# A change to a kernel

A Trainium2 kernel in raw Bass. Each change is traced through the code before it is run; then its result is given, and at the end why.

## The inputs

The reference program's inputs, by name, type and shape:

~~~text
x: float32 [8, 256, 128]
ctx_1024: float32 [8, 1601, 128]
mask_SxS2_fk0: float32 [256, 1601]
g_xattn: float32 [1]
g_ffn: float32 [1]
L0_xattn_Wq: float32 [128, 128]
L0_xattn_bq: float32 [128]
L0_xattn_Wk: float32 [128, 128]
L0_xattn_bk: float32 [128]
L0_xattn_Wv: float32 [128, 128]
L0_xattn_bv: float32 [128]
L0_xattn_Wo: float32 [128, 128]
L0_xattn_bo: float32 [128]
L0_ffn_W_fc: float32 [512, 128]
L0_ffn_b_fc: float32 [512]
L0_ffn_A_fc: float32 [16, 128]
L0_ffn_B_fc: float32 [512, 16]
L0_ffn_W_proj: float32 [128, 512]
L0_ffn_b_proj: float32 [128]
L0_ffn_A_proj: float32 [16, 512]
L0_ffn_B_proj: float32 [128, 16]
~~~

## The kernel

This version passes the check below. Parts that the changes do not touch are left out, as marked.

~~~python
import concourse.bass as bass
from concourse import mybir
from contextlib import ExitStack
def flamingo_block(nc, io):
    fp32, bf16, i32 = mybir.dt.float32, mybir.dt.bfloat16, mybir.dt.int32
    ALU = mybir.AluOpType
    ACT = mybir.ActivationFunctionType
    AX = mybir.AxisListType
    B, S, D = io["x"].shape
    KEYS = io["ctx_1024"].shape[1]
    F = io["L0_ffn_W_fc"].shape[0]
    RANK = io["L0_ffn_A_fc"].shape[0]
    P = 128
    NH, HD = 16, D // 16
    HG = 4
    G = NH // HG
    QT = S // P
    KT = -(-KEYS // P)
    TAIL = KEYS - (KT - 1) * P
    BANK = 512
    HALF = (KEYS + 1) // 2
    PARTS = 3
# ... lines 23 to 25 left out
    TR = TERMS * HD
    XR = 2 * PARTS
    KR = XR + TR
    FC = F // P
# ... lines 30 to 32 left out
    PLAIN_TOP = 1024.0
    EPS = 1e-5
    QMAX = 127.0
# ... lines 36 to 41 stand in the diff
    def settled(eng, sem_, value):
        eng.wait_ge(sem_, value)
        eng.sem_inc(passed, 1)
    def cuts(width):
        return [(a, min(a + BANK, width)) for a in range(0, width, BANK)]
    with ExitStack() as ctx:
        def sb(name, shape, dt):
            return ctx.enter_context(nc.sbuf_tensor(name, shape, dt))
        def sem(name):
            return ctx.enter_context(nc.semaphore(name))
        ps = ctx.enter_context(nc.psum_tensor("ps", [P, 8, BANK], fp32))
# ... lines 53 to 66 stand in the diff
        b_qk = sb("b_qk", [P, 3], fp32)
        bv_all = sb("bv_all", [P, D], fp32)
        w_o = sb("w_o", [P, G, D], fp32)
# ... lines 70 to 78 stand in the diff
        rng = sb("rng", [P, 4], fp32)
        stat_t = sb("stat_t", [PARTS, 1], fp32)
        stat_d = sb("stat_d", [PARTS, PARTS], fp32)
        allstat = sb("allstat", [P, PARTS], fp32)
        plain = sb("plain", [P, 1], fp32)
        general_i = sb("general_i", [1, 1], i32)
        half_neg = sb("half_neg", [P, B * QT], fp32)
# ... lines 86 to 90 left out
        mx_neg = sb("mx_neg", [P, 2, HG * QT], fp32)
        mx_res = sb("mx_res", [P, 2, HG * QT], fp32)
        mx_bf = sb("mx_bf", [P, 2, HG * QT, PARTS], bf16)
        w_fcT = sb("w_fcT", [P, F], fp32)
# ... lines 95 to 108 stand in the diff
        k_full = pt_flat[:, 0:2 * KEYS].rearrange("p (b k) -> p b k", b=2)
        qn = ot_flat[:, 0:TOK].rearrange("p (t d) -> p t d", d=D)
        qc = ot_flat[:, TOK:2 * TOK].rearrange("p (t d) -> p t d", d=D)
        qsq = ot_flat[:, 2 * TOK:3 * TOK].rearrange("p (t d) -> p t d", d=D)
# ... lines 113 to 118 left out
        mT_res = k_op[:, m_off + 2 * KT * S:m_off + 4 * KT * S].bitcast(fp32)
        mask0 = v_in[:, :, :].rearrange("p t d -> p (t d)")[:, 0:KEYS]
        m0_off = m_off + 4 * KT * S
# ... lines 122 to 127 stand in the diff
        wf_b = v_op[:, 3, 0:4, :, :].rearrange("p t h c -> p (t h c)")
        wf_r = v_in[:, 0:4, :].rearrange("p t d -> p (t d)")
        wp_r = v_in[:, 4:8, :].rearrange("p t d -> p (t d)")
        inv_s = sb("inv_s", [P, 4], fp32)
        a_fc = sb("a_fc", [RANK, D], fp32)
        bl_fc = sb("bl_fc", [P, FC, RANK], fp32)
        a_pj = v_op[0:RANK, 0, 4:8, :, :].rearrange("p t h c -> p (t h c)")
# ... lines 135 to 146 stand in the diff
        passed = sem("passed")
        x_loaded = sem("x_loaded")
        proj_loaded = sem("proj_loaded")
        mask_loaded = sem("mask_loaded")
        ffn_loaded = sem("ffn_loaded")
        wo_loaded = sem("wo_loaded")
        consts = sem("consts")
# ... lines 154 to 160 left out
        xnT_sb = sem("xnT_sb")
# ... lines 162 to 166 left out
        mT_ps = sem("mT_ps")
        mT_sb = sem("mT_sb")
        mT_split = sem("mT_split")
        m0_split = sem("m0_split")
        ext_in = sem("ext_in")
        ext_flag = sem("ext_flag")
        ext_out = sem("ext_out")
        stat_ready = sem("stat_ready")
        stat_ps = sem("stat_ps")
        stat_diag = sem("stat_diag")
        stat_bc = sem("stat_bc")
        flag_ready = sem("flag_ready")
        wq_ready = sem("wq_ready")
# ... lines 180 to 182 left out
        weff_sb = sem("weff_sb")
        v_op_set = sem("v_op_set")
        ctx_loaded = [sem(f"ctx_loaded{p}") for p in range(2)]
        kv_stored = [sem(f"kv_stored{p}") for p in range(2)]
        ctxT_ps = sem("ctxT_ps")
# ... lines 188 to 191 left out
        v_ev = sem("v_ev")
        k_split = sem("k_split")
        kq_loaded = [sem(f"kq_loaded{g}") for g in range(G)]
        v_loaded = sem("v_loaded")
        v_op_ready = sem("v_op_ready")
# ... lines 197 to 202 left out
        s2_ready = sem("s2_ready")
        exp_done = sem("exp_done")
        pv_done = sem("pv_done")
# ... lines 206 to 217 stand in the diff
        h_sb = sem("h_sb")
        out_ps = sem("out_ps")
        out_ready = sem("out_ready")
        out_stored = [sem(f"out_stored{p}") for p in range(2)]
        block = ctx.enter_context(nc.Block())
        TT = (KT + 3) // 4
        CH = cuts(KEYS)
# ... lines 225 to 227 left out
        def _(sp):
            sp.dma_start(x_sb[:, :, :], io["x"].rearrange("b (t p) d -> p (b t) d", p=P)).then_inc(x_loaded, 16)
# ... lines 230 to 233 left out
            sp.dma_start(bv_all[:, :], io["L0_xattn_bv"].rearrange("(a d) -> a d", a=1).to_broadcast([P, D])).then_inc(proj_loaded, 16)
            sp.dma_start(mask_q[:, :, :], io["mask_SxS2_fk0"].rearrange("(t p) k -> p t k", p=P)).then_inc(mask_loaded, 16)
            sp.dma_start(mask0[:, :], io["mask_SxS2_fk0"][0:1, :].to_broadcast([P, KEYS])).then_inc(mask_loaded, 16)
            sp.wait_ge(wq_ready, 1)
            for j in range(HG):
                sp.dma_start(w_o[32 * j:32 * j + HD, :, :],
                             io["L0_xattn_Wo"].rearrange("(g j d) n -> j d g n", g=G, j=HG)[j]).then_inc(wo_loaded, 16)
            sp.dma_start(w_o[HD:HD + 1, 0, :], io["L0_xattn_bo"].rearrange("(a d) -> a d", a=1)).then_inc(wo_loaded, 16)
            sp.wait_ge(m0_split, 1)
            for a in range(PARTS):
                sp.dma_start(ext[PARTS + a:PARTS + a + 1, :], m0_hi[0:1, a * KEYS:(a + 1) * KEYS]).then_inc(ext_in, 16)
# ... lines 245 to 249 left out
            def load_ctx(b, p):
                full = (KT - 1) * P
                sp.dma_start(ctx_in[:, p, 0:KT - 1, :],
                             io["ctx_1024"][b, 0:full, :].rearrange("(t p) d -> p t d", p=P)).then_inc(ctx_loaded[p], 16)
                sp.dma_start(ctx_in[0:TAIL, p, KT - 1, :], io["ctx_1024"][b, full:KEYS, :]).then_inc(ctx_loaded[p], 16)
            def store_kv(b, p):
                for a in range(PARTS):
# ... lines 257 to 280 stand in the diff
                    sp.dma_start(kv_k[XR + HD * r0:XR + HD * (r0 + np_), g, :, :],
                                 k_scr[b, h0:h0 + HG, 0:np_, :, :].rearrange("h a d k -> (a d) h k")).then_inc(kq_loaded[g], 16)
                src = q_scr[h0:h0 + HG, :, :, bass.ds(b * S, S)].rearrange("h t d s -> (t d) h s")
                sp.dma_start(q1_op[XR:KR, g, :, :], src).then_inc(kq_loaded[g], 16)
                sp.dma_start(q2_op[XR:KR, g, :].rearrange("r (h s) -> r h s", h=HG), src).then_inc(kq_loaded[g], 16)
# ... lines 286 to 306 stand in the diff
        @block.gpsimd
        def _(pool):
            n = [0]
            def link(ins):
                n[0] += 1
                ins.then_inc(pool_chain, 1)
                pool.wait_ge(pool_chain, n[0])
# ... lines 314 to 317 left out
            nc.gpsimd.tensor_copy(identb[:, :], ident[:, :]).then_inc(consts, 1)
            link(nc.gpsimd.memset(sel[:, :], 0.0))
            nc.gpsimd.affine_select(out=sel[:, :].rearrange("p (j r) -> p j r", j=HG), in_=sel[:, :].rearrange("p (j r) -> p j r", j=HG),
                                    compare_op=ALU.not_equal, fill=1.0, base=-HD,
                                    pattern=[[-32, HG], [0, 32]], channel_multiplier=1).then_inc(consts, 1)
            link(nc.gpsimd.memset(ones_m[:, :], 0.0))
# ... lines 324 to 330 stand in the diff
            nc.gpsimd.tensor_tensor(ln_rstd[:, :], ln_var[:, :], half_neg[:, :], ALU.pow).then_inc(rstd_ready, 1)
            for t0, t1 in ((0, KT - 1), (KT - 1, KT)):
                rows = P if t0 == 0 else TAIL
# ... lines 334 to 336 left out
                    pool.wait_ge(mT_sb, KT)
                link(nc.gpsimd.tensor_copy(maskT[0:rows, t0:t1, 0, :], full))
                link(nc.gpsimd.tensor_tensor(res, full, maskT[0:rows, t0:t1, 0, :], ALU.subtract))
# ... lines 340 to 346 stand in the diff
            def spread_v(b, g):
                src = v_in[:, :, HD * HG * g:HD * HG * (g + 1)].rearrange("p t (h d) -> p t h d", h=HG)
                nc.gpsimd.tensor_copy(v_op[:, g, 0:KT - 1, :, 0:HD], src[:, 0:KT - 1])
                nc.gpsimd.tensor_copy(v_op[0:TAIL, g, KT - 1, :, 0:HD], src[0:TAIL, KT - 1]).then_inc(v_op_ready, 1)
            def split_max(u, par):
                settled(pool, mx_ready, u + 1)
                nc.gpsimd.tensor_copy(mx_bf[:, par, :, 0], mx_neg[:, par, :]).then_inc(mx_split, 1)
                pool.wait_ge(mx_split, 4 * u + 1)
                nc.gpsimd.tensor_tensor(mx_res[:, par, :], mx_neg[:, par, :], mx_bf[:, par, :, 0], ALU.subtract).then_inc(mx_split, 1)
                settled(pool, mx_split, 4 * u + 2)
# ... lines 357 to 363 stand in the diff
                split_max(nxt, (g + 1) % 2)
                if g == G - 1:
# ... lines 366 to 371 left out
            with pool.Fori(0, B - 1) as i:
                for g in range(G):
# ... lines 374 to 387 stand in the diff
            act.dma_start(wp_in, io["L0_ffn_W_proj"]).then_inc(ffn_loaded, 16)
            act.dma_start(gates[:, 0:1], io["g_xattn"].rearrange("(a d) -> a d", a=1).to_broadcast([P, 1])).then_inc(ffn_loaded, 16)
            act.dma_start(gates[:, 1:2], io["g_ffn"].rearrange("(a d) -> a d", a=1).to_broadcast([P, 1])).then_inc(ffn_loaded, 16)
# ... lines 391 to 396 left out
            act.dma_start(b_pj[:, :], io["L0_ffn_b_proj"].rearrange("(a d) -> a d", a=1).to_broadcast([P, D])).then_inc(ffn_loaded, 16)
            act.wait_ge(ffn_loaded, 160)
            act.activation(tgates[:, :], gates[:, :], ACT.Tanh).then_inc(act_chain, 1)
# ... lines 400 to 402 left out
            nc.scalar.mul(blT_pj[:, :], bank(6)[0:RANK, 0:D], 2.0).then_inc(lora_sb, 1)
            for c in range(4):
                act.wait_ge(xnT_ps, c + 1)
                act.activation(xnT[:, c * BANK:(c + 1) * BANK], bank(c), ACT.Copy).then_inc(xnT_sb, 1)
# ... lines 407 to 414 left out
            for t in range(KT):
                r = key_rows(t)
                act.wait_ge(mT_ps, t + 1)
                act.activation(mT_full[0:r, t * S:(t + 1) * S], bank(4 + t % 2)[0:r, 0:S], ACT.Copy).then_inc(mT_sb, 1)
            act.wait_ge(weff_ps, 1)
            act.activation(w_fcT[:, :], bank(6), ACT.Copy).then_inc(weff_sb, 1)
            act.wait_ge(weff_ps, 2)
            act.activation(w_pjT[:, :, :].rearrange("p c d -> p (c d)"), bank(7), ACT.Copy).then_inc(weff_sb, 1)
# ... lines 423 to 425 left out
            with act.Fori(0, B // 2) as i:
                for p in range(2):
                    b = 2 * i + p
                    def take_ctx(c):
                        m = TT * b + c
                        lo, hi = CH[c]
                        act.wait_ge(v_ps, m + 1)
                        act.wait_ge(ctxT_ps, m + 1)
                        act.activation(ctxT[:, p, lo:hi], bank(c % 2)[:, 0:hi - lo], ACT.Copy).then_inc(ctxT_sb, 1)
                    def take_k(c):
                        m = TT * b + c
                        lo, hi = CH[c]
                        act.wait_ge(k_ps, m + 1)
                        act.activation(k_full[:, p, lo:hi], bank(2 + c % 2)[:, 0:hi - lo], ACT.Identity, bias=b_qk[:, 1:2])
                        act.activation(k_pool[:, p, 0, lo:hi], bank(2 + c % 2)[:, 0:hi - lo], ACT.Identity, bias=b_qk[:, 1:2]).then_inc(k_ev, 1)
                    act.wait_ge(k_split, b + 1)
                    act.wait_ge(kv_stored[p], 80 * (i + 1))
# ... lines 443 to 447 left out
            def take_max(u, g):
                act.wait_ge(mxT_ps, u + 1)
                act.activation(q2_op[0:PARTS, g, :], bank(6 + g % 2)[:, :].bitcast(bf16)[0:PARTS, :], ACT.Copy).then_inc(mxT_sb, 1)
            def unit(i, g, last):
                for t in range(KT):
                    step = KT * (G * i + g) + t
                    r = key_rows(t)
                    slot = (KT * g + t) % 4
                    for h in range(2):
# ... lines 457 to 459 left out
                        act.activation(pt[0:r, slot, h * BANK:(h + 1) * BANK], bank(4 + h)[0:r, :], ACT.Exp).then_inc(exp_done, 1)
# ... lines 461 to 463 left out
            with act.Fori(0, B - 1) as i:
                for g in range(G):
# ... lines 466 to 472 stand in the diff
                    act.wait_ge(xT2_ps, b + 1)
                    act.activation(x_nT[:, p, :], bank(3)[:, 0:S], ACT.Copy).then_inc(xT2_sb, 1)
                    for c in range(FC):
                        if c % 2 == 0:
                            act.wait_ge(h_ps, FC // 2 * b + c // 2 + 1)
# ... lines 478 to 480 left out
        def _(dve):
            n = [0]
            def link(ins):
                n[0] += 1
                ins.then_inc(dve_chain, 1)
# ... lines 486 to 492 stand in the diff
            dve.wait_ge(x_loaded, 16)
            link(nc.vector.reduce_sum(ln_sum[:, :], x_sb[:, :, :], AX.X))
            link(nc.vector.tensor_scalar(ln_mean[:, :], ln_sum[:, :], 1.0 / D, None, ALU.mult))
            link(nc.vector.tensor_tensor(qc[:, :, :], x_sb[:, :, :], bc(ln_mean[:, :]), ALU.subtract))
            link(nc.vector.tensor_tensor(qsq[:, :, :], qc[:, :, :], qc[:, :, :], ALU.mult))
            nc.vector.reduce_sum(ln_var[:, :], qsq[:, :, :], AX.X).then_inc(ln_ready, 1)
# ... lines 499 to 502 left out
            nc.vector.tensor_tensor(qn[:, :, :], qc[:, :, :], bc(ln_rstd[:, :]), ALU.mult).then_inc(xn_ready, 1)
# ... lines 504 to 506 left out
            nc.vector.tensor_tensor(m0_hi[0:1, 2 * KEYS:3 * KEYS], m0_res[0:1, :], m0_hi[0:1, KEYS:2 * KEYS], ALU.subtract).then_inc(m0_split, 1)
# ... lines 508 to 518 left out
            nc.vector.tensor_reduce(stat[:, 1:2], wp_in, AX.X, ALU.max, apply_absolute_value=True).then_inc(stat_ready, 1)
            dve.wait_ge(stat_ps, 1)
            link(nc.vector.reduce_max(stat_t[:, :], bank(5)[0:PARTS, 0:P], AX.X))
            nc.vector.tensor_scalar(stat_d[:, :], ident[0:PARTS, 0:PARTS], stat_t[:, 0:1], None, ALU.mult).then_inc(stat_diag, 1)
# ... lines 523 to 528 left out
            for k, (w, r_) in enumerate(((wf_in, wf_r), (wp_in, wp_r))):
# ... lines 530 to 533 left out
                nc.vector.tensor_tensor(r_, wf_b, w, ALU.add).then_inc(wq_ready, 1)
                dve.wait_ge(wq_ready, 2 + k)
            dve.wait_ge(q_ev, 4)
            nc.vector.tensor_tensor(q_res[:, :], q_full[:, :], q_bf[:, 0, :], ALU.subtract).then_inc(q_split, 1)
# ... lines 538 to 540 left out
            nc.vector.tensor_tensor(q_bf[:, 2, :], q_res[:, :], q_bf[:, 1, :], ALU.subtract).then_inc(q_split, 1)
            dve.wait_ge(ext_in, 48)
            dve.wait_ge(consts, 7)
            nc.vector.tensor_scalar(extf[:, :], ext[:, :], plain[0:XR, 0:1], None, ALU.mult).then_inc(ext_flag, 1)
# ... lines 545 to 548 left out
            with dve.Fori(0, B // 2) as i:
                for p in range(2):
                    b = 2 * i + p
                    dve.wait_ge(kv_stored[p], 80 * (i + 1))
                    for c in range(TT):
                        dve.wait_ge(v_ps, TT * b + c + 1 + 8)
                        tiles = min(4, KT - 4 * c)
                        rows = P if tiles == 4 else TAIL
                        nc.vector.tensor_tensor(v_out[0:rows, p, 4 * c:4 * c + tiles, :],
                                                bank(4 + c % 2)[0:rows, 0:tiles * D].rearrange("p (t d) -> p t d", d=D),
                                                bv_all[0:rows, :].unsqueeze(1).to_broadcast([rows, tiles, D]),
                                                ALU.add).then_inc(v_ev, 1)
                    dve.wait_ge(k_ev, TT * (b + 1) + 2)
                    nc.vector.tensor_tensor(k_res[:, :], k_full[:, p, :], k_pool[:, p, 0, :], ALU.subtract).then_inc(ksub, 1)
                    dve.wait_ge(ksub, 2 * b + 1)
                    nc.vector.tensor_copy(k_pool[:, p, 1, :], k_res[:, :]).then_inc(ksub, 1)
                    dve.wait_ge(ksub, 2 * b + 2)
                    nc.vector.tensor_tensor(k_pool[:, p, 2, :], k_res[:, :], k_pool[:, p, 1, :], ALU.subtract).then_inc(k_split, 1)
            def chunk(i, g, c):
                u = G * i + g
                qh, half = c // 2, c % 2
                lo = half * HALF
# ... lines 571 to 574 left out
                nc.vector.tensor_tensor_reduce(out=two[:, 0:width], in0=two[:, 0:width],
                                               in1=mask_q[:, qh % QT, lo:lo + width], scale=1.0, scalar=-3.4e38,
                                               op0=ALU.add, op1=ALU.max,
                                               accum_out=mx_part[:, g % 2, qh, half:half + 1]).then_inc(s1_done, 1)
                if c == CHUNKS - 1:
# ... lines 580 to 595 stand in the diff
                chunk(0, 1, c)
            with dve.Fori(0, B - 1) as i:
                for g in range(G):
# ... lines 599 to 639 stand in the diff
                for t in range(QT):
                    dve.wait_ge(out_ps, QT * b + t + 1)
                    nc.vector.scalar_tensor_tensor(out=out_sb[:, p, t, :], in0=bank(6 + t)[:, 0:D],
                                                   scalar=tgates[:, 1:2], in1=x_res[:, p, t, :],
# ... lines 644 to 650 stand in the diff
            pe.wait_ge(consts, 7)
            pe.wait_ge(ffn_loaded, 160)
            for c in range(FC):
                m = nc.tensor.transpose(bank(7)[0:RANK, c * P:(c + 1) * P], bl_fc[:, c, :], ident[:, :])
            m.then_inc(lora_ps, 1)
            nc.tensor.transpose(bank(6)[0:RANK, 0:P], bl_pj[:, :], ident[:, :]).then_inc(lora_ps, 1)
# ... lines 657 to 662 left out
            for c in range(4):
                pe.wait_ge(xnT_sb, c + 1)
                nc.tensor.matmul(bank(c), w_qkv[:, 0, :], xnT[:, c * BANK:(c + 1) * BANK], start=True, stop=True).then_inc(q_ps, 1)
# ... lines 666 to 675 left out
            nc.tensor.transpose(bank(5)[0:PARTS, 0:P], stat[:, :], ident[:, :]).then_inc(stat_ps, 1)
            pe.wait_ge(stat_diag, 1)
            nc.tensor.matmul(bank(5)[:, 0:PARTS], ones_f[:, :], stat_d[:, :], start=True, stop=True).then_inc(stat_ps, 1)
# ... lines 679 to 694 left out
            with pe.Fori(0, B // 2) as i:
                for p in range(2):
                    b = 2 * i + p
                    def turn(c):
                        pe.wait_ge(ctxT_sb, TT * b + c + 1)
# ... lines 700 to 702 left out
                        m.then_inc(ctxT_ps, 1)
                    def project(c):
                        n_ = TT * b + c
                        lo, hi = CH[c]
                        pe.wait_ge(ctxT_sb, n_ + 1 + 2)
                        pe.wait_ge(k_ev, n_ + 1)
                        nc.tensor.matmul(bank(2 + c % 2)[:, 0:hi - lo], w_qkv[:, 1, :], ctxT[:, p, lo:hi],
                                         start=True, stop=True).then_inc(k_ps, 1)
                        pe.wait_ge(v_ev, n_ + 1)
# ... lines 712 to 716 left out
                    pe.wait_ge(ctx_loaded[p], 32 * (i + 1))
# ... lines 718 to 723 left out
            def chunk(i, g, c):
                u = G * i + g
                slot = g % G
                qh, half = c // 2, c % 2
                h, qt = qh // QT, qh % QT
                lo = half * HALF
                width = min(HALF, KEYS - lo)
# ... lines 731 to 745 stand in the diff
                m.then_inc(mxT_ps, 1)
            def sweep2(i, g, t, arm):
                slot = g % G
# ... lines 749 to 752 left out
                for k in range(2):
# ... lines 754 to 756 left out
                    if arm == "general":
                        for a in range(PARTS):
                            nc.tensor.matmul(out.rearrange("p (h s) -> p h s", h=2), identb[0:r, 0:r],
# ... lines 760 to 766 stand in the diff
                        m = nc.tensor.matmul(out, ones_m[:, 0:r], q2_op[:, slot, 2 * k * S:(2 * k + 2) * S],
                                             start=False, stop=True)
                    m.then_inc(s2_ready, 1)
            def multiply_v(i, g, t):
                step = KT * (G * i + g) + t
                r = key_rows(t)
                if t == 0:
                    pe.wait_ge(v_op_ready, G * i + g + 1)
                pe.wait_ge(exp_done, 2 * step + 2)
                for h in range(HG):
                    m = nc.tensor.matmul(bank(6 + g % 2)[32 * h:32 * h + 32, 0:S], v_op[0:r, g, t, h, :],
# ... lines 778 to 783 stand in the diff
                    if t + 1 < KT:
# ... lines 785 to 792 stand in the diff
                            chunk(i, ahead, c % CHUNKS)
                    multiply_v(i, g, t)
            def either(body):
                with pe.If(general != 0):
# ... lines 797 to 828 stand in the diff
                    m = nc.tensor.matmul(bank(4 + c // 2)[:, (c % 2) * S:(c % 2 + 1) * S], w_fcT[:, c * P:(c + 1) * P],
                                         x_nT[:, p, :], start=True, stop=True)
                    if c % 2:
                        m.then_inc(h_ps, 1)
                for t in range(QT):
                    for c in range(FC):
                        pe.wait_ge(h_sb, FC * b + c + 1)
                        m = nc.tensor.matmul(bank(6 + t)[:, 0:D], hT[:, p, c, t * P:(t + 1) * P], w_pjT[:, c, :],
                                             start=(c == 0), stop=(c == FC - 1))
# ... lines 838 to 844 stand in the diff
        'L0_ffn_B_fc', 'L0_ffn_W_proj', 'L0_ffn_b_proj', 'L0_ffn_A_proj', 'L0_ffn_B_proj']
def kernel(**inputs):
# ... lines 847 to 852 left out
    for name in _INS:
        a = _np.ascontiguousarray(inputs[name])
        arrays[f"in_{name}"] = a
        io[name] = nc.dram_tensor(f"in_{name}", a.shape, _mybir.dt.from_np(a.dtype), kind="ExternalInput").ap()
    shape = arrays["in_x"].shape
    io["out"] = nc.dram_tensor("out_0", shape, _mybir.dt.float32, kind="ExternalOutput").ap()
# ... lines 859 to 861 left out
~~~

## The check

Each version is built for the chip and then run in the instruction-level simulator with its race detector on. The run must end, and the outputs must be finite and agree with the reference within bounds. A version can fail by a data race, a semaphore race, a deadlock, NaN or inf, wrong values, a read of memory that it has not written, or a refusal by the build. The simulator fills memory that was never written with NaN and refuses most reads of bytes that still belong to an earlier tile.

## Change 1, to the kernel above

~~~diff
--- before.py
+++ after.py
@@ -36,6 +36,8 @@
     MAGIC = 1.5 * 2.0 ** 23
     CHUNKS = 2 * QT * HG
     LEAD = 5
+    R_STEP, INV_STEP, Y_STEP = 2, 3, 7
+    LN_STEPS = (0, 2, 4, 6, 8, 12)
     MX_STEP = 10
     def key_rows(t):
         return P if t < KT - 1 else TAIL
@@ -53,14 +55,15 @@
         def bank(n):
             return ps[:, n, :]
         k_op = sb("k_op", [P, G * HG * KEYS], bf16)
-        q1_op = sb("q1_op", [KR, G, HG, S], bf16)
-        q2_op = sb("q2_op", [KR, G, HG * S], bf16)
+        q1_op = sb("q1_op", [P, G, HG, S], bf16)
+        q2_op = sb("q2_op", [P, G, HG * S], bf16)
         v_in = sb("v_in", [P, KT, D], fp32)
         v_op = sb("v_op", [P, G, KT, HG, 32], fp32)
         mask_q = sb("mask_q", [P, QT, KEYS], fp32)
         maskT = sb("maskT", [P, KT, PARTS, S], bf16)
-        x_sb = sb("x_sb", [P, B * QT, D], fp32)
-        ot = sb("ot", [P, B * G, S], fp32)
+        x_all = sb("x_all", [P, QT + B * QT, D], fp32)
+        x_sb = x_all[:, QT:, :]
+        work = sb("work", [P, B * G * S], fp32)
         pt = sb("pt", [P, 4, HG * S], fp32)
         junk = sb("junk", [P, HALF], fp32)
         w_qkv = sb("w_qkv", [P, 3, D], fp32)
@@ -70,9 +73,8 @@
         sel = sb("sel", [P, P], fp32)
         ident = sb("ident", [P, P], fp32)
         identb = sb("identb", [P, P], bf16)
-        ones_m = sb("ones_m", [KR, P], bf16)
+        ones_m = sb("ones_m", [P, P], bf16)
         ones_f = sb("ones_f", [PARTS, P], fp32)
-        ext = sb("ext", [XR, KEYS], bf16)
         gates = sb("gates", [P, 2], fp32)
         tgates = sb("tgates", [P, 2], fp32)
         stat = sb("stat", [P, PARTS], fp32)
@@ -95,14 +97,17 @@
         w_pjT = sb("w_pjT", [P, FC, D], fp32)
         b_fc = sb("b_fc", [P, FC], fp32)
         b_pj = sb("b_pj", [P, D], fp32)
-        l_sum = sb("l_sum", [P, 2, QT], fp32)
-        l_rstd = sb("l_rstd", [P, 2, QT], fp32)
+        l_sum = sb("l_sum", [P, QT], fp32)
+        l_mean = sb("l_mean", [P, QT], fp32)
+        l_var = sb("l_var", [P, QT], fp32)
+        l_rstd = sb("l_rstd", [P, QT], fp32)
         kv_k = k_op[:, :].rearrange("p (g h k) -> p g h k", g=G, h=HG)
-        k_pool = k_op[:, 0:2 * PARTS * KEYS].rearrange("p (b a k) -> p b a k", b=2, a=PARTS)
-        off = 2 * PARTS * KEYS + (2 * PARTS * KEYS) % 2
-        v_out = k_op[:, off:off + 4 * KT * D].bitcast(fp32).rearrange("p (b t d) -> p b t d", b=2, t=KT)
-        k_res = k_op[:, off + 4 * KT * D:off + 4 * KT * D + 2 * KEYS].bitcast(fp32)
-        ot_flat = ot[:, :, :].rearrange("p u s -> p (u s)")
+        off = 2 * HG * KEYS
+        k_pool = k_op[:, off:off + 2 * PARTS * KEYS].rearrange("p (b a k) -> p b a k", b=2, a=PARTS)
+        v_flat = v_op[:, :, :, :, :].rearrange("p g t h c -> p (g t h c)")
+        v_out = v_flat[:, 0:2 * KT * D].rearrange("p (b t d) -> p b t d", b=2, t=KT)
+        k_res = v_flat[:, 2 * KT * D:2 * KT * D + KEYS]
+        ot_flat = work[:, :]
         ctx_in = ot_flat[:, 0:2 * KT * D].rearrange("p (b t d) -> p b t d", b=2, t=KT)
         ctxT = ot_flat[:, 2 * KT * D:2 * KT * D + 2 * KEYS].rearrange("p (b k) -> p b k", b=2)
         pt_flat = pt[:, :, :].rearrange("p n s -> p (n s)")
@@ -122,6 +127,7 @@
         m0_hi = k_op[:, m0_off:m0_off + PARTS * KEYS]
         m0_res = q_res[:, 0:KEYS]
         extf = junk[:, :].bitcast(bf16)[0:XR, 0:KEYS]
+        ext = v_op[0:XR, 2, 4:KT, :, :].rearrange("p t h c -> p (t h c)").bitcast(bf16)[:, 0:KEYS]
         wf_in = v_op[:, 0, 0:4, :, :].rearrange("p t h c -> p (t h c)")
         wp_in = v_op[:, 1, 0:4, :, :].rearrange("p t h c -> p (t h c)")
         wf_a = v_op[:, 2, 0:4, :, :].rearrange("p t h c -> p (t h c)")
@@ -135,12 +141,19 @@
         bl_pj = sb("bl_pj", [P, RANK], fp32)
         blT_fc = v_op[0:RANK, 1, 4:8, :, :].rearrange("p t h c -> p (t h c)")
         blT_pj = sb("blT_pj", [RANK, D], fp32)
-        v_flat = v_op[:, :, :, :, :].rearrange("p g t h c -> p (g t h c)")
-        x_mid, x_res, x_c, x_n, out_sb = [
-            v_flat[:, k * 2 * QT * D:(k + 1) * 2 * QT * D].rearrange("p (b t d) -> p b t d", b=2, t=QT) for k in range(5)]
-        x_nT = v_flat[:, 10 * QT * D:12 * QT * D].rearrange("p (b s) -> p b s", b=2)
-        otn = pt_flat[:, 0:2 * G * S].rearrange("p (b g s) -> p b g s", b=2, g=G)
-        hT = pt_flat[:, 2 * G * S:2 * G * S + 2 * FC * S].rearrange("p (b c s) -> p b c s", b=2, c=FC)
+        out_sb = v_flat[:, 0:2 * QT * D].rearrange("p (b t d) -> p b t d", b=2, t=QT)
+        x_nT = v_flat[:, 2 * QT * D:4 * QT * D].rearrange("p (b s) -> p b s", b=2)
+        x_nS = v_flat[:, 4 * QT * D:6 * QT * D].rearrange("p (b t d) -> p b t d", b=2, t=QT)
+        x_res = v_flat[:, 6 * QT * D:8 * QT * D].rearrange("p (b t d) -> p b t d", b=2, t=QT)
+        hT = pt_flat[:, 0:2 * FC * S].rearrange("p (b c s) -> p b c s", b=2, c=FC)
+        o_raw = work[:, 0:2 * S].rearrange("p (b s) -> p b s", b=2)
+        o_inv = work[:, 2 * S:3 * S]
+        otn = work[:, 3 * S:3 * S + G * S].rearrange("p (g s) -> p g s", g=G)
+        w0 = 7 * S
+        x_c = work[:, w0:w0 + QT * D].rearrange("p (t d) -> p t d", t=QT)
+        x_q = work[:, w0 + QT * D:w0 + 2 * QT * D].rearrange("p (t d) -> p t d", t=QT)
+        w1 = w0 + 2 * QT * D
+        x_n = work[:, w1:w1 + (1 + B) * QT * D].rearrange("p (t d) -> p t d", d=D)
         k_scr = nc.dram_tensor("k_scr", [B, NH, PARTS, HD, KEYS], bf16, kind="Internal").ap()
         q_scr = nc.dram_tensor("q_scr", [NH, TERMS, HD, B * S], bf16, kind="Internal").ap()
         v_scr = nc.dram_tensor("v_scr", [B, KT, P, D], fp32, kind="Internal").ap()
@@ -206,12 +219,16 @@
         o_done = sem("o_done")
         r_ps = sem("r_ps")
         r_inv = sem("r_inv")
-        otn_sb = sem("otn_sb")
+        o_norm = sem("o_norm")
         y_ps = sem("y_ps")
         mid_ready = sem("mid_ready")
-        mid_sum = sem("mid_sum")
-        mid_rstd = sem("mid_rstd")
+        ln2 = sem("ln2")
+        var2 = sem("var2")
+        rstd2 = sem("rstd2")
         xn2_ready = sem("xn2_ready")
+        work_set = sem("work_set")
+        stage_ready = sem("stage_ready")
+        zeroed = sem("zeroed")
         xT2_ps = sem("xT2_ps")
         xT2_sb = sem("xT2_sb")
         h_ps = sem("h_ps")
@@ -257,24 +274,29 @@
                     sp.dma_start(k_scr[b, :, a, :, :], k_pool[:, p, a, :]).then_inc(kv_stored[p], 16)
                 sp.dma_start(v_scr[b, 0:KT - 1, :, :].rearrange("t p d -> p t d"), v_out[:, p, 0:KT - 1, :]).then_inc(kv_stored[p], 16)
                 sp.dma_start(v_scr[b, KT - 1, 0:TAIL, :], v_out[0:TAIL, p, KT - 1, :]).then_inc(kv_stored[p], 16)
-            sp.wait_ge(xnT_sb, 4)
             sp.wait_ge(q_ps, 4)
             load_ctx(0, 0)
             load_ctx(1, 1)
-            with sp.Fori(0, B // 2) as i:
+            def zero_rows(g):
+                sp.dma_start(kv_k[KR:P, g, :, :], zeros_src).then_inc(zeroed, 16)
+            zeros_src = q1_op[KR:P, :, :, :].rearrange("r g h s -> r (g h s)")[:, 0:KEYS].unsqueeze(1).to_broadcast([P - KR, HG, KEYS])
+            sp.wait_ge(ext_flag, 1)
+            def first_rows(g):
+                sp.dma_start(kv_k[0:XR, g, :, :], extf[:, :].unsqueeze(1).to_broadcast([XR, HG, KEYS])).then_inc(ext_out, 16)
+            for g in range(2):
+                zero_rows(g)
+                first_rows(g)
+            def leave(b, p):
+                sp.wait_ge(k_split, b + 1 + 2)
+                settled(sp, v_ev, TT * (b + 1) + 2)
+                store_kv(b, p)
+            with sp.Fori(0, B // 2 - 1) as i:
                 for p in range(2):
-                    sp.wait_ge(k_split, 2 * i + p + 1 + 2)
-                    sp.wait_ge(v_ev, TT * (2 * i + p + 1) + 2)
-                    store_kv(2 * i + p, p)
-                    sp.wait_ge(ctxT_ps, TT * (2 * i + p + 1))
-                    nxt = (2 * i + p + 2) % B
-                    load_ctx(nxt, p)
+                    settled(sp, ctxT_ps, TT * (2 * i + p + 1))
+                    load_ctx(2 * i + p + 2, p)
+                    leave(2 * i + p, p)
             for p in range(2):
-                sp.wait_ge(kv_stored[p], 80 * (B // 2 + 1))
-                sp.wait_ge(ctx_loaded[p], 32 * (B // 2 + 1))
-            sp.wait_ge(ext_flag, 1)
-            for g in range(G):
-                sp.dma_start(kv_k[0:XR, g, :, :], extf[:, :].unsqueeze(1).to_broadcast([XR, HG, KEYS])).then_inc(ext_out, 16)
+                leave(B - 2 + p, p)
             def load_unit(b, g):
                 h0 = HG * g
                 for r0, np_ in ((0, 3), (3, 2), (5, 1)):
@@ -286,21 +308,28 @@
             def load_v(b):
                 sp.dma_start(v_in[:, 0:KT - 1, :], v_scr[b, 0:KT - 1, :, :].rearrange("t p d -> p t d")).then_inc(v_loaded, 16)
                 sp.dma_start(v_in[0:TAIL, KT - 1, :], v_scr[b, KT - 1, 0:TAIL, :]).then_inc(v_loaded, 16)
+            sp.wait_ge(kv_stored[0], 80 * 2)
+            load_unit(0, 0)
+            load_unit(0, 1)
             load_v(0)
-            for g in range(G):
+            for p in range(2):
+                sp.wait_ge(kv_stored[p], 80 * (B // 2 + 1))
+            for g in range(2, G):
+                zero_rows(g)
+                first_rows(g)
                 load_unit(0, g)
             with sp.Fori(1, B) as i:
                 for g in range(G):
                     if g == 0:
-                        sp.wait_ge(v_op_ready, G * i)
+                        settled(sp, v_op_ready, G * i)
                         load_v(i)
-                    sp.wait_ge(o_done, G * i + g + 1)
+                    settled(sp, o_done, G * i + g + 1)
                     load_unit(i, g)
             def store_out(b, p):
                 sp.dma_start(io["out"][b].rearrange("(t p) d -> p t d", p=P), out_sb[:, p, :, :]).then_inc(out_stored[p], 16)
             with sp.Fori(0, B // 2) as i:
                 for p in range(2):
-                    sp.wait_ge(out_ready, QT * (2 * i + p + 1))
+                    settled(sp, out_ready, QT * (2 * i + p + 1))
                     store_out(2 * i + p, p)
             for p in range(2):
                 sp.wait_ge(out_stored[p], 16 * (B // 2 + 1))
@@ -324,7 +353,8 @@
             nc.gpsimd.memset(ones_m[0:PARTS, :], 1.0).then_inc(consts, 1)
             nc.gpsimd.memset(ones_f[:, :], 1.0).then_inc(consts, 1)
             nc.gpsimd.memset(ext[:, :], 1.0).then_inc(consts, 1)
-            nc.gpsimd.memset(q1_op[0:XR, :, :, :], 0.0).then_inc(consts, 1)
+            nc.gpsimd.memset(q1_op[:, :, :, :], 0.0).then_inc(consts, 1)
+            link(nc.gpsimd.memset(q2_op[:, :, :], 0.0))
             nc.gpsimd.memset(q2_op[0:XR, :, :], 1.0).then_inc(consts, 1)
             pool.wait_ge(ln_ready, 1)
             link(nc.gpsimd.tensor_scalar(ln_var[:, :], ln_var[:, :], 1.0 / D, EPS, ALU.mult, ALU.add))
@@ -340,7 +370,10 @@
                 nc.gpsimd.tensor_copy(maskT[0:rows, t0:t1, 1, :], res).then_inc(mT_split, 1)
                 pool.wait_ge(mT_split, 1 if t0 == 0 else 3)
                 nc.gpsimd.tensor_tensor(maskT[0:rows, t0:t1, 2, :], res, maskT[0:rows, t0:t1, 1, :], ALU.subtract).then_inc(mT_split, 1)
-            pool.wait_ge(weff_sb, 2)
+            for p in range(2):
+                pool.wait_ge(kv_stored[p], 80 * (B // 2 + 1))
+            nc.gpsimd.memset(x_all[:, 0:QT, :], 0.0).then_inc(work_set, 1)
+            nc.gpsimd.memset(work[:, 0:7 * S], 1.0).then_inc(work_set, 1)
             link(nc.gpsimd.memset(v_op[:, :, :, :, :], 0.0))
             nc.gpsimd.memset(v_op[:, :, :, :, HD:HD + 1], 1.0).then_inc(v_op_set, 1)
             pool.wait_ge(v_op_set, 1)
@@ -357,7 +390,20 @@
                 nc.gpsimd.tensor_copy(mx_bf[:, par, :, 1], mx_res[:, par, :]).then_inc(mx_split, 1)
                 pool.wait_ge(mx_split, 4 * u + 3)
                 nc.gpsimd.tensor_tensor(mx_bf[:, par, :, 2], mx_res[:, par, :], mx_bf[:, par, :, 1], ALU.subtract).then_inc(mx_split, 1)
+            def rstd(n_):
+                settled(pool, var2, n_ + 1)
+                nc.gpsimd.tensor_scalar(l_var[:, :], l_sum[:, :], 1.0 / D, EPS, ALU.mult, ALU.add).then_inc(rstd2, 1)
+                pool.wait_ge(rstd2, 2 * n_ + 1)
+                nc.gpsimd.tensor_tensor(l_rstd[:, :], l_var[:, :], half_neg[:, 0:QT], ALU.pow).then_inc(rstd2, 1)
             def unit(i, g, last):
+                u = G * i + g
+                slot = (g - 1) % G
+                if g == 1:
+                    pool.wait_ge(mid_ready, i + 1 + 1)
+                pool.wait_ge(r_inv, u + 1 + 1)
+                nc.gpsimd.tensor_tensor(otn[:, slot, :], o_raw[:, slot % 2, :], o_inv, ALU.mult).then_inc(o_norm, 1)
+                if g == 1:
+                    rstd(i)
                 if last and g == G - 1:
                     return
                 nxt = G * i + g + 1
@@ -374,14 +420,9 @@
                     unit(i, g, False)
             for g in range(G):
                 unit(B - 1, g, True)
-            def rstd(b, p):
-                settled(pool, mid_sum, b + 1)
-                nc.gpsimd.tensor_scalar(l_sum[:, p, :], l_sum[:, p, :], 1.0 / D, EPS, ALU.mult, ALU.add).then_inc(mid_rstd, 1)
-                pool.wait_ge(mid_rstd, 2 * b + 1)
-                nc.gpsimd.tensor_tensor(l_rstd[:, p, :], l_sum[:, p, :], half_neg[:, 0:QT], ALU.pow).then_inc(mid_rstd, 1)
-            with pool.Fori(0, B // 2) as i:
-                for p in range(2):
-                    rstd(2 * i + p, p)
+            pool.wait_ge(r_inv, B * G + 1 + 1)
+            nc.gpsimd.tensor_tensor(otn[:, G - 1, :], o_raw[:, (G - 1) % 2, :], o_inv, ALU.mult).then_inc(o_norm, 1)
+            rstd(B)
         @block.scalar
         def _(act):
             act.dma_start(wf_in.rearrange("p (c d) -> p c d", c=FC), io["L0_ffn_W_fc"].rearrange("(c p) d -> p c d", p=P)).then_inc(ffn_loaded, 16)
@@ -466,7 +507,7 @@
                     unit(i, g, False)
             for g in range(G):
                 unit(B - 1, g, True)
-            act.wait_ge(o_done, B * G + 4)
+            act.wait_ge(xn2_ready, B + 1 + 1)
             with act.Fori(0, B // 2) as i:
                 for p in range(2):
                     b = 2 * i + p
@@ -486,7 +527,8 @@
                 dve.wait_ge(dve_chain, n[0])
             nc.vector.memset(w_o[:, :, :], 0.0).then_inc(wq_ready, 1)
             for s_, d_ in ((ctxT_sb, 2), (k_ev, 2), (v_ps, 8), (v_ev, 2), (k_split, 2), (pv_done, 4), (o_done, 4),
-                           (kv_stored[0], 80), (kv_stored[1], 80), (out_stored[0], 16), (out_stored[1], 16), (otn_sb, 1)):
+                           (kv_stored[0], 80), (kv_stored[1], 80), (out_stored[0], 16), (out_stored[1], 16),
+                           (r_inv, 1), (o_norm, 1), (mid_ready, 1), (xn2_ready, 1)):
                 dve.sem_inc(s_, d_)
             def bc(ap):
                 return ap.unsqueeze(2).to_broadcast([P, B * QT, D])
@@ -580,16 +622,54 @@
                     dve.wait_ge(s1_done, pos + 1)
                     nc.vector.tensor_reduce(mx_neg[:, g % 2, :], mx_part[:, g % 2, :, :], AX.X, ALU.max,
                                             negate=True).then_inc(mx_ready, 1)
+            def invert(u, par):
+                dve.wait_ge(o_norm, u + 1)
+                dve.wait_ge(r_ps, u + 1)
+                nc.vector.reciprocal(o_inv, bank(6 + par)[:, S:2 * S]).then_inc(r_inv, 1)
+            def tiles(ap, n_):
+                return ap[:, QT * n_:QT * (n_ + 1), :] if isinstance(n_, int) else ap[:, bass.ds(QT * n_, QT), :]
+            def take_y(n_):
+                dve.wait_ge(y_ps, n_ + 1)
+                nc.vector.scalar_tensor_tensor(out=tiles(x_all, n_), in0=bank(7)[:, 0:QT * D].rearrange("p (t d) -> p t d", t=QT),
+                                               scalar=tgates[:, 0:1], in1=tiles(x_all, n_),
+                                               op0=ALU.mult, op1=ALU.add).then_inc(mid_ready, 1)
+            def norm_step(n_, k):
+                xm = tiles(x_all, n_)
+                if k == 0:
+                    settled(dve, mid_ready, n_ + 1 + 1)
+                    nc.vector.reduce_sum(l_mean[:, :], xm, AX.X).then_inc(ln2, 1)
+                elif k == 1:
+                    dve.wait_ge(ln2, 4 * n_ + 1)
+                    nc.vector.tensor_scalar(l_mean[:, :], l_mean[:, :], 1.0 / D, None, ALU.mult).then_inc(ln2, 1)
+                elif k == 2:
+                    dve.wait_ge(ln2, 4 * n_ + 2)
+                    nc.vector.tensor_tensor(x_c, xm, l_mean[:, :].unsqueeze(2).to_broadcast([P, QT, D]), ALU.subtract).then_inc(ln2, 1)
+                elif k == 3:
+                    dve.wait_ge(ln2, 4 * n_ + 3)
+                    nc.vector.tensor_tensor(x_q, x_c, x_c, ALU.mult).then_inc(ln2, 1)
+                elif k == 4:
+                    dve.wait_ge(ln2, 4 * n_ + 4)
+                    nc.vector.reduce_sum(l_sum[:, :], x_q, AX.X).then_inc(var2, 1)
+                else:
+                    dve.wait_ge(rstd2, 2 * n_ + 2)
+                    nc.vector.tensor_tensor(tiles(x_n, n_), x_c, l_rstd[:, :].unsqueeze(2).to_broadcast([P, QT, D]),
+                                            ALU.mult).then_inc(xn2_ready, 1)
             def unit(i, g, last):
+                u = G * i + g
                 for t in range(KT):
                     for c in range(chunk_pos(t + LEAD), chunk_pos(t + 1 + LEAD)):
                         ahead = g + 1 + c // CHUNKS
                         if not (last and ahead >= G):
                             chunk(i, ahead, c % CHUNKS)
-                u = G * i + g
+                    if t == INV_STEP:
+                        invert(u, (g - 1) % 2)
+                    if g == 0 and t == Y_STEP + 1:
+                        take_y(i)
+                    if g == 1 and t in LN_STEPS:
+                        norm_step(i, LN_STEPS.index(t))
                 dve.wait_ge(pv_done, KT * (u + 1) + 4)
-                nc.vector.tensor_copy(ot[:, bass.ds(u, 1), :] if not last else ot[:, u:u + 1, :],
-                                      bank(6 + g % 2)[:, 0:S].unsqueeze(1)).then_inc(o_done, 1)
+                dve.wait_ge(o_norm, u + 1)
+                nc.vector.tensor_copy(o_raw[:, g % 2, :], bank(6 + g % 2)[:, 0:S]).then_inc(o_done, 1)
             for c in range(CHUNKS):
                 chunk(0, 0, c)
             for c in range(chunk_pos(LEAD)):
@@ -599,41 +679,17 @@
                     unit(i, g, False)
             for g in range(G):
                 unit(B - 1, g, True)
-            e1 = sem("e1")
+            invert(B * G, 1)
+            take_y(B)
+            for k in range(len(LN_STEPS)):
+                norm_step(B, k)
             e2 = sem("e2")
-            dve.wait_ge(o_done, B * G + 4)
-            def attend(b, p):
-                for k in range(2):
-                    dve.wait_ge(r_ps, 2 * b + k + 1)
-                    inv = junk[:, 0:BANK]
-                    dve.wait_ge(otn_sb, 2 * b + k + 1)
-                    nc.vector.reciprocal(inv, bank(k)).then_inc(r_inv, 1)
-                    dve.wait_ge(r_inv, 2 * b + k + 1)
-                    nc.vector.tensor_tensor(otn[:, p, 2 * k:2 * k + 2, :],
-                                            ot[:, bass.ds(G * b + 2 * k, 2), :],
-                                            inv.rearrange("p (g s) -> p g s", g=2), ALU.mult).then_inc(otn_sb, 1)
-                dve.wait_ge(y_ps, b + 1)
-                nc.vector.scalar_tensor_tensor(out=x_mid[:, p, :, :], in0=bank(2)[:, 0:QT * D].rearrange("p (t d) -> p t d", t=QT),
-                                               scalar=tgates[:, 0:1], in1=x_sb[:, bass.ds(QT * b, QT), :],
-                                               op0=ALU.mult, op1=ALU.add).then_inc(mid_ready, 1)
-                dve.wait_ge(mid_ready, b + 1)
-                nc.vector.reduce_sum(l_sum[:, p, :], x_mid[:, p, :, :], AX.X).then_inc(e1, 1)
-                dve.wait_ge(e1, 4 * b + 1)
-                nc.vector.tensor_scalar(l_sum[:, p, :], l_sum[:, p, :], 1.0 / D, None, ALU.mult).then_inc(e1, 1)
-                dve.wait_ge(e1, 4 * b + 2)
-                nc.vector.tensor_tensor(x_c[:, p, :, :], x_mid[:, p, :, :],
-                                        l_sum[:, p, :].unsqueeze(2).to_broadcast([P, QT, D]), ALU.subtract).then_inc(e1, 1)
-                dve.wait_ge(e1, 4 * b + 3)
-                nc.vector.tensor_tensor(x_n[:, p, :, :], x_c[:, p, :, :], x_c[:, p, :, :], ALU.mult).then_inc(e1, 1)
-                dve.wait_ge(e1, 4 * b + 4)
-                nc.vector.reduce_sum(l_sum[:, p, :], x_n[:, p, :, :], AX.X).then_inc(mid_sum, 1)
+            def stage(b, p):
+                nc.vector.tensor_copy(x_nS[:, p, :, :], tiles(x_n, b + 1)).then_inc(stage_ready, 1)
                 nc.vector.scalar_tensor_tensor(out=x_res[:, p, :, :],
                                                in0=b_pj[:, :].unsqueeze(1).to_broadcast([P, QT, D]),
-                                               scalar=tgates[:, 1:2], in1=x_mid[:, p, :, :],
+                                               scalar=tgates[:, 1:2], in1=tiles(x_all, b + 1),
                                                op0=ALU.mult, op1=ALU.add).then_inc(e2, 1)
-                dve.wait_ge(mid_rstd, 2 * b + 2)
-                nc.vector.tensor_tensor(x_n[:, p, :, :], x_c[:, p, :, :],
-                                        l_rstd[:, p, :].unsqueeze(2).to_broadcast([P, QT, D]), ALU.mult).then_inc(xn2_ready, 1)
             def finish(b, p, i):
                 dve.wait_ge(e2, b + 1)
                 dve.wait_ge(out_stored[p], 16 * (i + 1))
@@ -644,7 +700,7 @@
                                                    op0=ALU.mult, op1=ALU.add).then_inc(out_ready, 1)
             with dve.Fori(0, B // 2) as i:
                 for p in range(2):
-                    attend(2 * i + p, p)
+                    stage(2 * i + p, p)
                     finish(2 * i + p, p, i)
         @block.tensor
         def _(pe):
@@ -731,15 +787,20 @@
                 pos = CHUNKS * u + c
                 if c == 0:
                     pe.wait_ge(kq_loaded[slot], 80 * (i + g // G + 1))
+                    if slot == 2:
+                        pe.wait_ge(ext_out, 64)
+                        pe.wait_ge(zeroed, 64)
                 if not (isinstance(i, int) and pos < 2):
                     pe.wait_ge(s1_done, pos - 1)
                 for k, (a, z) in enumerate(cuts(width)):
                     m = nc.tensor.matmul(ps[:, 2 * half + k, 0:z - a], q1_op[:, slot, h, qt * P:(qt + 1) * P],
-                                         kv_k[0:KR, slot, h, lo + a:lo + z], start=True, stop=True)
+                                         kv_k[:, slot, h, lo + a:lo + z], start=True, stop=True)
                 m.then_inc(s1_ready, 1)
-            def turn_max(u, slot):
+            def turn_max(u, slot, batch):
                 pe.wait_ge(mx_split, 4 * (u + 1))
-                pe.wait_ge(o_done, u + 3)
+                pe.wait_ge(r_inv, u + 1)
+                if slot == 1:
+                    pe.wait_ge(mid_ready, batch + 1 + 1)
                 rows = bank(6 + slot % 2)[:, :].bitcast(bf16)
                 for j in range(HG * QT):
                     m = nc.tensor.transpose(rows[0:PARTS, j * P:(j + 1) * P], mx_bf[:, slot % 2, j, :], identb[:, :])
@@ -760,7 +821,7 @@
                                              maskT[0:r, t, a, :].unsqueeze(1).to_broadcast([r, 2, S]),
                                              start=(a == 0), stop=False)
                     for h in range(2 * k, 2 * k + 2):
-                        m = nc.tensor.matmul(out[:, (h % 2) * S:(h % 2 + 1) * S], kv_k[0:KR, slot, h, t * P:t * P + r],
+                        m = nc.tensor.matmul(out[:, (h % 2) * S:(h % 2 + 1) * S], kv_k[:, slot, h, t * P:t * P + r],
                                              q2_op[:, slot, h * S:(h + 1) * S],
                                              start=(arm != "general"), stop=(arm != "general"))
                     if arm == "general":
@@ -778,6 +839,16 @@
                                          pt[0:r, (KT * g + t) % 4, h * S:(h + 1) * S],
                                          start=(t == 0), stop=(t == KT - 1))
                 m.then_inc(pv_done, 1)
+            def spread_sums(u, par):
+                pe.wait_ge(o_done, u + 4)
+                nc.tensor.matmul(bank(6 + par)[:, S:2 * S], sel[:, :], o_raw[:, par, :], start=True, stop=True).then_inc(r_ps, 1)
+            def project_o(n_):
+                pe.wait_ge(o_norm, G * n_ + 1 + 1)
+                for t in range(QT):
+                    for g in range(G):
+                        m = nc.tensor.matmul(bank(7)[:, t * D:(t + 1) * D], otn[:, g, t * P:(t + 1) * P], w_o[:, g, :],
+                                             start=(g == 0), stop=(g == G - 1))
+                m.then_inc(y_ps, 1)
             def unit(i, g, last, arm):
                 for t in range(KT):
                     final = last and g == G - 1
@@ -785,8 +856,12 @@
                         sweep2(i, g, t + 1, arm)
                     elif not final:
                         sweep2(i, g + 1, 0, arm)
+                    if t == R_STEP:
+                        spread_sums(G * i + g, (g - 1) % 2)
+                    if g == 0 and t == Y_STEP:
+                        project_o(i)
                     if t == MX_STEP and not final:
-                        turn_max(G * i + g + 1, (g + 1) % G)
+                        turn_max(G * i + g + 1, (g + 1) % G, i)
                     for c in range(chunk_pos(t + LEAD), chunk_pos(t + 1 + LEAD)):
                         ahead = g + 1 + c // CHUNKS
                         if not (last and ahead >= G):
@@ -797,32 +872,26 @@
                     body("general")
                 with pe.Else():
                     body("plain")
-            pe.wait_ge(ext_out, 64)
+            pe.wait_ge(ext_out, 32)
+            pe.wait_ge(zeroed, 32)
+            pe.wait_ge(wo_loaded, 80)
+            pe.wait_ge(work_set, 2)
             for c in range(CHUNKS):
                 chunk(0, 0, c)
             for c in range(chunk_pos(LEAD)):
                 chunk(0, 1, c)
-            turn_max(0, 0)
+            turn_max(0, 0, 0)
             either(lambda arm: sweep2(0, 0, 0, arm))
             with pe.Fori(0, B - 1) as i:
                 either(lambda arm: [unit(i, g, False, arm) for g in range(G)])
             either(lambda arm: [unit(B - 1, g, True, arm) for g in range(G)])
-            pe.wait_ge(o_done, B * G + 4)
-            pe.wait_ge(wo_loaded, 80)
-            def attend(b, p):
-                for k in range(2):
-                    nc.tensor.matmul(bank(k).rearrange("p (g s) -> p g s", g=2), sel[:, :], ot[:, bass.ds(G * b + 2 * k, 2), :],
-                                     start=True, stop=True).then_inc(r_ps, 1)
-                pe.wait_ge(otn_sb, 2 * b + 2 + 1)
+            spread_sums(B * G, 1)
+            pe.wait_ge(r_inv, B * G + 1 + 1)
+            project_o(B)
+            def ffn(b, p):
+                pe.wait_ge(stage_ready, b + 1)
                 for t in range(QT):
-                    for g in range(G):
-                        m = nc.tensor.matmul(bank(2)[:, t * D:(t + 1) * D], otn[:, p, g, t * P:(t + 1) * P], w_o[:, g, :],
-                                             start=(g == 0), stop=(g == G - 1))
-                m.then_inc(y_ps, 1)
-            def ffn(b, p):
-                pe.wait_ge(xn2_ready, b + 1)
-                for t in range(QT):
-                    m = nc.tensor.transpose(bank(3)[:, t * P:(t + 1) * P], x_n[:, p, t, :], ident[:, :])
+                    m = nc.tensor.transpose(bank(3)[:, t * P:(t + 1) * P], x_nS[:, p, t, :], ident[:, :])
                 m.then_inc(xT2_ps, 1)
                 pe.wait_ge(xT2_sb, b + 1)
                 for c in range(FC):
@@ -838,7 +907,6 @@
                     m.then_inc(out_ps, 1)
             with pe.Fori(0, B // 2) as i:
                 for p in range(2):
-                    attend(2 * i + p, p)
                     ffn(2 * i + p, p)
 _INS = ['x', 'ctx_1024', 'mask_SxS2_fk0', 'g_xattn', 'g_ffn', 'L0_xattn_Wq', 'L0_xattn_bq', 'L0_xattn_Wk', 'L0_xattn_bk',
         'L0_xattn_Wv', 'L0_xattn_bv', 'L0_xattn_Wo', 'L0_xattn_bo', 'L0_ffn_W_fc', 'L0_ffn_b_fc', 'L0_ffn_A_fc',
~~~

### Trace

1. Hunks in order.
- Constants for in-loop inversion, projection and layer norm steps.
- q1_op, q2_op and ones_m grow to 128 rows; x_all gains a pad tile; ot becomes work; ext loses its own buffer.
- k_pool moves to `off = 2 * HG * KEYS` in k_op; v_out and k_res move to v_op; ext moves into v_op group 2.
- Tail buffers are re-laid in v_flat, pt_flat and work.
- New semaphores: o_norm, ln2, var2, rstd2, work_set, stage_ready, zeroed.
- SP: zero_rows and first_rows for groups 0 and 1 move before the context loop; store and load order swaps; groups 2 and 3 come after it.
- Pool: new memsets, the otn product and rstd inside units.
- ACT: the tail wait becomes xn2_ready.
- DVE: invert, take_y, norm_step, stage.
- PE: 128-row contraction, spread_sums, project_o, split waits on ext_out and zeroed.

2. Sizes from printed lines. Banks hold 2S = 512 columns, so S = 256, QT = 2; four 512-column xnT pieces give B = 8. `LN_STEPS` reaches 12, so KT is at least 13; two halves of at most two banks keep KT at 16 or below; `rows = P if tiles == 4 else TAIL` needs a one-tile last chunk, so KT = 13. KEYS lies in 1537..1664. load_unit covers six terms of HD = 8, so KR = 6 + 48 = 54.

3. Do the views fit? work holds 8192 floats; x_n ends at 1792 + 512 + 9*256 = 4608, and ctx_in plus ctxT stay below 6700. v_flat holds 6656; v_out is 3328 and k_res ends by 4992. k_pool takes 6*KEYS of the last 8*KEYS. ext needs at most 1664 bf16 and has 2304. All fit.

4. Does v_out overwrite wp_in, a_pj or blT_fc while they are still needed? The DVE write waits `v_ps, TT * b + c + 1 + 8`. The first project waits `ctxT_sb, n_ + 1 + 2`, and ACT makes that copy only after `act.wait_ge(weff_ps, 2)`. The effective weights are already formed by then. The ext read by extf precedes k_res on DVE's own queue, and k_res additionally waits for k_ev. These overlaps are ordered.

5. 128-row operands: q1_op is zeroed in full; q2_op is zeroed with a link and then rows 0:6 set; ones_m is zeroed in full and rows 0:3 set. kv_k rows 54:128 come from zero_rows, whose source row has 4096 elements against at most 1664 read. The seven printed consts increments match `consts, 7`. No unwritten row reaches the matmul, provided the waits hold.

6. Unit pipeline, u = 0. PE at t = 2 waits `o_done, 4` (initial 4) and spreads o_raw[1], which Pool set to 1. DVE at t = 3 waits o_norm 1 (initial 1) and r_ps 1, raising r_inv to 2. Pool waits r_inv 2, writes otn[3], and raises o_norm to 2. PE at t = 7 waits o_norm 2 and projects into bank 7; multiply_v is then in bank 6. take_y raises mid_ready to 2, which turn_max for slot 1 and Pool at g = 1 wait for. The pad tile is zero and the sums are 1, so all values are finite.

7. Middle trip, u = 5 (i = 1, g = 1): spread waits o_done 9, invert waits o_norm 6, Pool waits r_inv 7. turn_max(6, 2, 1) waits r_inv 7, hence bank 6 has been both copied and inverted. Pool's rstd(1) waits var2 2, incremented by DVE at t = 8; DVE's t = 12 step waits rstd2 4, and PE's t = 10 wait on mx_split follows Pool's rstd. No cycle appears.

8. Last trip: spread_sums(32, 1) waits o_done 36 = 4 + 32; invert waits o_norm 33 = 1 + 32; project_o(8) waits 34. ACT waits xn2_ready 10 = 1 + 9. The counts close.

9. Early writes into groups 0 and 1. SP runs `sp.wait_ge(ext_flag, 1)`, then `sp.dma_start(kv_k[KR:P, g, :, :], zeros_src)` and first_rows for g = 0, 1. These bytes are k_op columns 0..8*KEYS on rows 54..127 and 0..5. Who else lives there? mT_res ends at m_off + 4*KT*S and m0_hi is `k_op[:, m0_off:m0_off + PARTS * KEYS]` with m0_off = m_off + 13312. The definition of m_off is left out, but the total must fit in 16*KEYS, so m_off is at most 13*KEYS - 13312, at most 8320. mT_res starts at m_off + 6656, and the mT_full read precedes it. Thus mT_full starts below 8*KEYS, at least 12296: it overlaps group 0 or 1 whatever m_off is.

10. What orders those writes after the mask split? ACT writes mT_full, raising mT_sb; Pool copies it (`full`) and subtracts from it, then raises mT_split. ext_flag comes from DVE after `ext_in, 48`, `consts, 7`, q_split and the stat chain. The printed part of that chain contains no wait on mT_split, and Pool's consts increments precede its mask work. Formerly first_rows waited on kv_stored for every batch, so k_pool writes and stores lay in between. That wait no longer precedes groups 0 and 1.

11. Could the stat chain close it? Its transpose uses bank 5, which mT also uses through `bank(4 + t % 2)`, so it may wait for ACT's evacuation. That would order ACT's writes, not Pool's later reads of mT_full, and a tail tile in bank 4 remains too. SP lines 245 to 249 are left out and could hold a wait; no printed line does. The store of q_scr is in the same position if its source lies low in k_op. The hazard stays open: DMA writes against Pool reads of mT_full.

12. PE waits `ext_out, 32` and `zeroed, 32`. SP issues groups 2 and 3 on the same semaphores without waiting for 32 itself; its kv_stored waits concern other DMAs. The Trainium skill on DMA says completion is not FIFO per issuing engine and that a shared semaphore's count can be filled by a later DMA's early completions. So the 32 can be met by a mixture of all four increments. This is a second fault, later in the run.

13. extf in junk is still read for groups 2 and 3 while DVE's first chunks may run; the visible output is `two`, whose definition is left out, so nothing is charged there.

14. Weighing: the earliest unsupported order is zero_rows and first_rows over the mask transpose's staging, before the context loop; the mixed count on ext_out and zeroed follows. Arithmetic and unit semaphores close. The forecast is a data race on k_op, with a semaphore race as the alternative and a pass only if unseen SP lines and a FIFO queue model cover both.

Verdict before the run: it fails with a data race (chance of passing: 35 in 100).

### Result

The version failed with a semaphore race.

~~~text
SemaphoreRace: SP (I-226) increments semaphore 176:zeroed from 32 to 48 and is not ordered after PE (I-3007)'s wait for it >= 32, which can be met by SP (I-86) (incremented it to 16), SP (I-88) (incremented it to 32) and also by SP (I-88) (incremented it to 32) and this update: on hardware the wait may pass after either.
~~~

## Trying a fix

Step 12 found it: SP (I-86) and SP (I-88) are groups 0 and 1's `zero_rows`; SP (I-226), group 2's, takes `zeroed` from 32 to 48 unordered against PE (I-3007). `ext_out` shares the slip. SP must see both at 32 before issuing group 2.

~~~diff
--- before.py
+++ after.py
@@ -315,4 +315,6 @@
             for p in range(2):
                 sp.wait_ge(kv_stored[p], 80 * (B // 2 + 1))
+            settled(sp, zeroed, 32)
+            settled(sp, ext_out, 32)
             for g in range(2, G):
                 zero_rows(g)
~~~

Each later increment now follows the two that PE's wait for 32 counts, which is enough for an at-least wait even where PE has not yet passed it. SP waits only for DMAs already issued, so no cycle arises, and the totals stay 64. The remaining risk is the overlap of the early group writes with mask staging in steps 9 to 11, which left-out lines may or may not order. A pass is likelier than not. Chance of passing: 77 in 100.

The patched version passed the check.

The run confirms that two waits on SP cure the reported race without a deadlock; the patched version was not run on a chip. Groups 2 and 3 lose only their overlap with any unfinished DMA of the first two. "SP must see both at 32" is too strong: one semaphore per group would also do. The extra increments of `passed` and the `ext_out` wait were not tested alone.

## Why change 1 failed

A wait for at least a count of DMA increments tolerates an increment that it did not count only where that increment is ordered after the wait, or after the increments that the wait counted. The message shows the first half in "is not ordered after". The Trainium skill's page on DMA states the hardware side: with two DMAs in flight on one semaphore, a later one's early engine completions can fill the count.

Before the change, PE's `pe.wait_ge(ext_out, 64)` asked for the whole total of four DMAs, so no further increment could help to meet it, and `zeroed` did not exist.

Chip harm is unclear. Before group 2, SP waits for every `kv_stored` total. The page says that an engine's semaphore write lands after its earlier writes, so those stores may already imply that groups 0 and 1 landed, if they use the same engines.

The trace in hindsight. Step 14 went wrong. Step 12 had the exact fault: "SP issues groups 2 and 3 on the same semaphores without waiting for 32 itself". Every deciding line there is printed. Step 14 still ranked it below the overlap of steps 9 to 11, which step 11 itself left "open" for want of unseen lines. A fault shown by printed lines should have outranked a suspicion.

The early writes into groups 0 and 1 stay where they were in the patched version, ahead of the added waits, and it passed, so the check found no race on k_op; the printed lines do not show what orders them. Step 9's "it overlaps group 0 or 1 whatever m_off is" was too firm: the line that places `mT_full` is among those left out.

To carry over. When a change splits a batch of DMAs on one semaphore into early and late groups and waits on a partial total, check that each later increment is ordered after that wait, or after the increments that it counts. Rank such a fault, shown by printed lines, above an overlap whose ordering lines are unseen.
